# A change to a kernel

A Trainium2 kernel in raw Bass. Each change is traced through the code before it is run; then its result is given, and at the end why.

## The inputs

From the reference program:

~~~python
kernel_name = 'mk_adaln_ffn_d1_seqx_r2_032373'
_drawn_inputs = setup_inputs
def setup_inputs(seed: int=0):
    np.random.seed(seed)
    _w = jnp.asarray
    def _rec_inputs():
        import jax
        import jax.numpy as jnp
        _rk = jax.random.key(seed)
        x = -0.000125 + 0.9999 * jax.random.normal(jax.random.fold_in(_rk, 1), (2, 2048, 512), jnp.float32)
        _lenS = 2048 - jax.random.randint(jax.random.fold_in(_rk, 7), (2,), 0, max(1, 2048 // 4) + 1, jnp.int32)
        _lenS2 = 2048 - jax.random.randint(jax.random.fold_in(_rk, 8), (2,), 0, max(1, 2048 // 4) + 1, jnp.int32)
        cond_1024 = jax.random.uniform(jax.random.fold_in(_rk, 11), (2, 512), jnp.float32, 0.0, 0.999927)
        return (x, cond_1024)
    x, cond_1024 = _rec_inputs()
    def _L0_cond_setup():
        import jax, jax.numpy as jnp
        import numpy as np
        DT = 0.001
        key = jax.random.key(seed)
        k1, k2 = jax.random.split(key)
        inputs = jax.random.normal(k1, (16, 1024, 512), dtype=jnp.float32)
        initial_state = jax.random.uniform(k2, (16, 512), dtype=jnp.float32)
        return {'inputs': inputs, 'initial_state': initial_state}
    _L0_cond_all = _L0_cond_setup()
    _L0_cond_in = {k: v for k, v in _L0_cond_all.items() if k in ()}
    del _L0_cond_all
    def _L0_ffn_setup():
        import jax, jax.numpy as jnp
        import numpy as np
        B, S, D = (4, 1024, 512)
        N_EXPERTS, EXPERT_SIZE = (16, 128)
        WIDTH = N_EXPERTS * EXPERT_SIZE
        key = jax.random.key(seed)
        k_x, k_w1, k_w2, k_g = jax.random.split(key, 4)
        x = jax.random.normal(k_x, (B, S, D), dtype=jnp.float32)
        w1 = jax.random.normal(k_w1, (D, WIDTH), dtype=jnp.float32) / np.sqrt(D).astype(np.float32)
        b1 = jnp.zeros((WIDTH,), dtype=jnp.float32)
        w2 = jax.random.normal(k_w2, (WIDTH, D), dtype=jnp.float32) / np.sqrt(WIDTH).astype(np.float32)
        b2 = jnp.zeros((D,), dtype=jnp.float32)
        return {'x': x, 'w1': w1, 'b1': b1, 'w2': w2, 'b2': b2}
    _L0_ffn_all = _L0_ffn_setup()
    _L0_ffn_in = {k: v for k, v in _L0_ffn_all.items() if k in ('w1', 'b1', 'w2', 'b2')}
    del _L0_ffn_all
    return {'x': x, 'cond_1024': cond_1024, 'L0_ffn_w1': _L0_ffn_in['w1'], 'L0_ffn_b1': _L0_ffn_in['b1'], 'L0_ffn_w2': _L0_ffn_in['w2'], 'L0_ffn_b2': _L0_ffn_in['b2']}
def setup_inputs(seed=0):
    import zlib
    import numpy as np
    out = dict(_drawn_inputs(seed))
    spreads = {'L0_ffn_b1': (0.0, 0.8), 'L0_ffn_b2': (0.0, 0.8)}
    factors = {}
    for name, (base, spread) in spreads.items():
        noise = np.random.default_rng([zlib.crc32(name.encode()), seed]).standard_normal(out[name].shape)
        drawn = base * np.exp(spread * noise) if base else spread * noise
        out[name] = jnp.asarray(drawn.astype(out[name].dtype))
    for name, factor in factors.items():
        out[name] = (out[name] * factor).astype(out[name].dtype)
    return out
~~~

## The kernel

This version passes the check below.

~~~python
from contextlib import ExitStack
import numpy as np
import concourse.bass as bass
from concourse import mybir
ALU = mybir.AluOpType
ACT = mybir.ActivationFunctionType
AXIS = mybir.AxisListType
F32 = mybir.dt.float32
BF16 = mybir.dt.bfloat16
I32 = mybir.dt.int32
P = 128
DT = 0.001
PER_DT = float(np.float32(1.0 / float(np.float32(DT))))
def spike_ffn(nc, x, x_turned, cond, cond_cols, w1, w_pairs, b1_cols, b2, out):
    B, S, D = x.shape
    F = w1.shape[1]
    BLK = S // P
    DC = D // P
    FC = F // P
    SUP = P // BLK
    NE = B * DC
    ROWS = B * S
    XQ = 4
    TQ = BLK // XQ
    XH = 8
    TH = BLK // XH
    WQ = 4
    STRIP = 32
    STRIPS = P // STRIP
    WARM = 8
    FAR = 4.0 * ROWS
    NOT_FIRST = 1024.0
    assert BLK == 16 and SUP == 8 and D == 512 and B == 2 and F == 2048
    x_blk = x.rearrange("b (p t) d -> b p t d", t=BLK)
    out_blk = out.rearrange("b (p t) d -> b p t d", t=BLK)
    out_rows = out.rearrange("b s d -> (b s) d")
    x_rows = x.rearrange("b s d -> (b s) d")
    x_sixteen = x_turned.rearrange("b d (k t) -> (b d k) t", t=BLK)
    def piece(q):
        return slice(q * TQ, (q + 1) * TQ)
    with ExitStack() as ctx:
        def sb(name, shape, dt=F32):
            return ctx.enter_context(nc.sbuf_tensor(name, shape, dt))
        def sem(name):
            return ctx.enter_context(nc.semaphore(name))
        def psum(name):
            return ctx.enter_context(nc.psum_tensor(name, [P, 512], F32))
        x_sb = [sb(f"x_sb{b}", [P, BLK, D]) for b in range(B)]
        w_sb = sb("w_sb", [P, FC, 2, D])
        w1_sb = sb("w1_sb", [P, DC, F])
        total_two = [sb(f"total_two{b}", [P, TH, D]) for b in range(B)]
        total = [sb(f"total{b}", [P, D]) for b in range(B)]
        block_sum = sb("block_sum", [P, B, DC, P + 1])
        level1 = sb("level1", [P, D])
        level2 = sb("level2", [P, DC * SUP])
        level2_before = sb("level2_before", [P, DC, SUP + 1])
        under = [sb(f"under{b}", [P, DC, P + 1]) for b in range(B)]
        idle_base = sb("idle_base", [P, D])
        idle_row = sb("idle_row", [P, D])
        b2_row = sb("b2_row", [P, D])
        weigh = sb("weigh", [P, 7 * P], BF16)
        same = sb("same", [P, D], BF16)
        hot = sb("hot", [P, NE, P])
        spk_t = sb("spk_t", [P, DC, P])
        ident = sb("ident", [P, P])
        ident_dt = sb("ident_dt", [P, P])
        upper = sb("upper", [P, P])
        ones = sb("ones", [P, P])
        block_keep = sb("block_keep", [P, D], BF16)
        group_keep = sb("group_keep", [P, DC * SUP], BF16)
        token_keep = sb("token_keep", [P, DC * BLK], BF16)
        b1_col = sb("b1_col", [P, FC])
        relu_b1 = sb("relu_b1", [P, FC])
        minus_relu_b1 = sb("minus_relu_b1", [P, FC])
        start_c = sb("start_c", [P, NE])
        goal = sb("goal", [P, 2, NE])
        half_ulp = sb("half_ulp", [P, 2, NE])
        start_t = sb("start_t", [P, 2, NE])
        below = sb("below", [P, 2, NE])
        theta_p = sb("theta_p", [P, 2, NE])
        theta_q = sb("theta_q", [P, 2, NE])
        theta_c = sb("theta_c", [P, 2, NE])
        theta = sb("theta", [P, 2, NE])
        part_i = sb("part_i", [P, 1], I32)
        strip_i = sb("strip_i", [P, 1], I32)
        strip_first = sb("strip_first", [P, 1])
        slot_i = sb("slot_i", [P, P], I32)
        slot_name = sb("slot_name", [P, P])
        sixteen_i = sb("sixteen_i", [P, NE], I32)
        sixteen_f = sb("sixteen_f", [P, NE])
        blocks_under = sb("blocks_under", [P, NE])
        sum_at = sb("sum_at", [P, NE])
        block_at = sb("block_at", [P, NE])
        sixteen_at = sb("sixteen_at", [P, NE], I32)
        some = sb("some", [P, NE])
        valid = sb("valid", [P, NE])
        far = sb("far", [P, NE])
        token_base = sb("token_base", [P, NE])
        rates = sb("rates", [P, NE, BLK])
        climb = sb("climb", [P, NE, BLK])
        under_16 = sb("under_16", [P, NE, BLK])
        tokens_under = sb("tokens_under", [P, NE])
        token = sb("token", [P, NE])
        met = sb("met", [P, NE])
        is_first = sb("is_first", [P, NE])
        leads = sb("leads", [P, NE])
        single = sb("single", [P, NE])
        leads_run = sb("leads_run", [P, NE])
        slot = sb("slot", [P, NE])
        not_single = sb("not_single", [P, NE])
        to_single = sb("to_single", [P, NE], I32)
        none_far = sb("none_far", [P, 1])
        from_general = sb("from_general", [P, 1], I32)
        general_x = sb("general_x", [P, D])
        to_general = sb("to_general", [P, 1], I32)
        over_two = sb("over_two", [P, NE])
        under_zero = sb("under_zero", [P, NE])
        checks = sb("checks", [P, 2])
        check_sums = sb("check_sums", [P, 2])
        slot_row = sb("slot_row", [P, 1])
        slot_rows = sb("slot_rows", [P, B])
        diagonal = sb("diagonal", [P, P])
        crowd = sb("crowd", [P, 1])
        redo_f = sb("redo_f", [P, 1])
        redo_i = sb("redo_i", [P, 1], I32)
        table_hidden = w_sb[:, :, 0, :]
        w2_sb = w_sb[:, :, 1, :]
        hidden = [w_sb[:, m // 4, 0, m % 4 * P:(m % 4 + 1) * P] for m in range(FC)]
        table_row = [w_sb[:, 4 + c, 0, :] for c in range(DC)]
        new_row = w_sb[:, 8, 0, :]
        again = x_sb[0]
        own_x = again[:, 0, :]
        own_run = again[:, 1, :]
        own_before = again[:, 2, :]
        own_after = again[:, 3, :]
        own_init = again[:, 4:6, :]
        old_floor = again[:, 6, :]
        end_floor = again[:, 7, :]
        own_floor = again[:, 8, :]
        own_near = again[:, 9, :].bitcast(I32)
        own_spk = again[:, 10, :]
        own_row = again[:, 11, :]
        own_rate = again[:, 12, :]
        own_at = sb("own_at", [P, 1])
        own_at_i = sb("own_at_i", [P, 1], I32)
        own_token = sb("own_token", [P, 1])
        is_last = sb("is_last", [P, 1])
        ps_turn = psum("ps_turn")
        ps_met = psum("ps_met")
        ps_small = psum("ps_small")
        ps_idle = psum("ps_idle")
        ps_table = [psum(f"ps_table{c}") for c in range(DC)]
        ps_spread = [ps_met, ps_turn]
        ps_slots = ps_met
        ps_hidden = [ps_turn, ps_small]
        ps_out = ps_idle
        x_in = [[sem(f"x_in{b}_{h}") for h in range(XH)] for b in range(B)]
        w_in = [sem(f"w_in{m}") for m in range(FC)]
        w2_first_in = sem("w2_first_in")
        w1_in = [sem(f"w1_in{i}") for i in range(WQ)]
        start_in = sem("start_in")
        b1_in = sem("b1_in")
        b2_in = sem("b2_in")
        const_ready = sem("const_ready")
        ones_ready = sem("ones_ready")
        pool_step = sem("pool_step")
        dve_step = sem("dve_step")
        act_step = sem("act_step")
        scaled_ready = sem("scaled_ready")
        b1_ready = sem("b1_ready")
        table_hidden_ready = sem("table_hidden_ready")
        table_summed = sem("table_summed")
        table_rows_ready = sem("table_rows_ready")
        totals_ready = sem("totals_ready")
        totals_turned = sem("totals_turned")
        sums_ready = sem("sums_ready")
        sixteen_listed = sem("sixteen_listed")
        sixteen_got = [sem(f"sixteen_got{b}") for b in range(B)]
        token_ready = sem("token_ready")
        token_spread = sem("token_spread")
        met_counted = sem("met_counted")
        leads_ready = sem("leads_ready")
        leads_before = sem("leads_before")
        slot_ready = sem("slot_ready")
        hot_ready = sem("hot_ready")
        slots_found = sem("slots_found")
        singles_listed = sem("singles_listed")
        general_listed = sem("general_listed")
        general_got = sem("general_got")
        odd_ready = sem("odd_ready")
        redo_ready = sem("redo_ready")
        strip_first_ready = sem("strip_first_ready")
        strips_summed = sem("strips_summed")
        strips_copied = sem("strips_copied")
        idle_summed = sem("idle_summed")
        idle_copied = sem("idle_copied")
        idle_ready = sem("idle_ready")
        idle_added = [[sem(f"idle_added{b}_{q}") for q in range(XQ)] for b in range(B)]
        idle_stored = [sem(f"idle_stored{b}") for b in range(B)]
        spk_ready = sem("spk_ready")
        hidden_summed = sem("hidden_summed")
        hidden_ready = sem("hidden_ready")
        out_summed = sem("out_summed")
        row_ready = sem("row_ready")
        singles_scattered = sem("singles_scattered")
        general_scattered = sem("general_scattered")
        again_init_in = sem("again_init_in")
        again_turned = sem("again_turned")
        again_at_ready = sem("again_at_ready")
        again_got = sem("again_got")
        again_spk_ready = sem("again_spk_ready")
        again_spk_turned = sem("again_spk_turned")
        again_spk_copied = sem("again_spk_copied")
        again_hidden_summed = sem("again_hidden_summed")
        again_hidden_ready = sem("again_hidden_ready")
        again_out_summed = sem("again_out_summed")
        again_row_ready = sem("again_row_ready")
        again_scattered = sem("again_scattered")
        passed = sem("passed")
        loop_step = sem("loop_step")
        def over(ap, n):
            return ap.rearrange("p (t o) -> p t o", o=1).to_broadcast([P, ap.shape[1], n])
        def along(ap, m):
            return ap.rearrange("p (o k) -> p o k", o=1).to_broadcast([P, m, ap.shape[1]])
        def own(b):
            return slice(b * DC, (b + 1) * DC)
        def redo_count(eng):
            return eng.value_load(redo_i[0:1, 0:1], min_val=1, max_val=BLK + 1)
        block = ctx.enter_context(nc.Block())
        @block.sync
        def _(sp):
            def load_pair(m):
                sp.dma_start(w_sb[:, m, :, :], w_pairs[m * P:(m + 1) * P, :, :]).then_inc(w_in[m], 16)
            def load_x(h):
                b, half = h // XH, h % XH
                tokens = slice(half * TH, (half + 1) * TH)
                sp.dma_start(x_sb[b][:, tokens, :], x_blk[b, :, tokens, :]).then_inc(x_in[b][half], 16)
            sp.dma_start(w_sb[:, 0, 0, :], w_pairs[0:P, 0, :]).then_inc(w_in[0], 16)
            sp.dma_start(w_sb[:, 0, 1, :], w_pairs[0:P, 1, :]).then_inc(w2_first_in, 16)
            load_pair(1)
            sp.dma_start(start_c[:, :], cond_cols).then_inc(start_in, 16)
            load_x(0)
            load_pair(2)
            load_x(1)
            load_x(2)
            for m in range(3, FC):
                load_pair(m)
                for h in (2 * m - 3, 2 * m - 2):
                    if h < B * XH:
                        load_x(h)
            sp.dma_start(b2_row[:, :], b2.rearrange("(o d) -> o d", o=1).to_broadcast([P, D])).then_inc(b2_in, 16)
            for i in range(WQ):
                part = slice(i * (F // WQ), (i + 1) * (F // WQ))
                sp.dma_start(w1_sb[:, :, part], w1.rearrange("(c p) f -> p c f", p=P)[:, :, part]).then_inc(w1_in[i], 16)
            def store_idle(b, q):
                sp.wait_ge(idle_added[b][q], 1)
                sp.dma_start(out_blk[b, :, piece(q), :], x_sb[b][:, piece(q), :]).then_inc(idle_stored[b], 16)
            for b in range(B):
                for q in range(XQ):
                    store_idle(b, q)
            for b in range(B):
                sp.wait_ge(idle_stored[b], 16 * XQ)
        @block.gpsimd
        def _(pool):
            steps = [0]
            def chain(ins):
                steps[0] += 1
                ins.then_inc(pool_step, 1)
                pool.wait_ge(pool_step, steps[0])
            chain(pool.memset(ones[:, :], 1.0))
            pool.sem_inc(ones_ready, 1)
            chain(pool.memset(ident[:, :], 0.0))
            chain(pool.memset(ident_dt[:, :], 0.0))
            chain(pool.memset(weigh[:, :], NOT_FIRST))
            pool.affine_select(out=ident[:, :], in_=ident[:, :], compare_op=ALU.not_equal, fill=1.0, base=0,
                               pattern=[[-1, P]], channel_multiplier=1).then_inc(const_ready, 1)
            pool.affine_select(out=ident_dt[:, :], in_=ident_dt[:, :], compare_op=ALU.not_equal, fill=DT, base=0,
                               pattern=[[-1, P]], channel_multiplier=1).then_inc(const_ready, 1)
            pool.affine_select(out=upper[:, :], in_=ones[:, :], compare_op=ALU.is_gt, fill=0.0, base=0,
                               pattern=[[1, P]], channel_multiplier=-1).then_inc(const_ready, 1)
            pool.iota(part_i[:, :], pattern=[[1, 1]], base=0, channel_multiplier=1).then_inc(const_ready, 1)
            pool.iota(slot_i[:, :], pattern=[[1, P]], base=1, channel_multiplier=0).then_inc(const_ready, 1)
            pool.iota(sixteen_i[:, :], pattern=[[P * P, NE]], base=0, channel_multiplier=P).then_inc(const_ready, 1)
            pool.affine_select(out=weigh[:, :], in_=weigh[:, :], compare_op=ALU.is_gt, fill=1.0, base=3 * P,
                               pattern=[[-1, 7 * P]], channel_multiplier=1).then_inc(const_ready, 1)
            last_row = pool.to_reg(ROWS - 1)
            for b in range(B):
                pool.wait_ge(sixteen_listed, b + 1)
                for c in range(DC):
                    col = b * DC + c
                    pool.indirect_dma_start(out=rates[:, col, :], out_offset=None, in_=x_sixteen,
                                            in_offset=bass.IndirectOffsetOnAxis(ap=sixteen_at[:, col:col + 1], axis=0)
                                            ).then_inc(sixteen_got[b], 16)
            def add_row(to, row):
                pool.indirect_dma_start(out=out_rows, out_offset=bass.IndirectOffsetOnAxis(ap=to, axis=0),
                                        in_=row, in_offset=None, bounds_check=last_row, oob_is_err=False,
                                        compute_op=ALU.add).then_inc(singles_scattered, 16)
            pool.wait_ge(singles_listed, 1)
            for b in range(B):
                if b == 1:
                    pool.wait_ge(general_listed, 1)
                    pool.indirect_dma_start(out=general_x[:, :], out_offset=None, in_=x_rows,
                                            in_offset=bass.IndirectOffsetOnAxis(ap=from_general[:, :], axis=0)
                                            ).then_inc(general_got, 16)
                pool.wait_ge(idle_stored[b], 16 * XQ)
                for c in range(DC):
                    col = b * DC + c
                    pool.wait_ge(table_rows_ready, c + 1)
                    add_row(to_single[:, col:col + 1], table_row[c])
            pool.wait_ge(redo_ready, 1)
            redo = redo_count(pool)
            pool.wait_ge(row_ready, 1)
            pool.indirect_dma_start(out=out_rows, out_offset=bass.IndirectOffsetOnAxis(ap=to_general[:, :], axis=0),
                                    in_=new_row, in_offset=None, bounds_check=last_row, oob_is_err=False
                                    ).then_inc(general_scattered, 16)
            with pool.If(redo > 1):
                pool.wait_ge(singles_scattered, 16 * NE)
                pool.wait_ge(general_scattered, 16)
                pool.dma_start(own_init, cond.rearrange("(o b) d -> o b d", o=1).to_broadcast([P, B, D])).then_inc(
                    again_init_in, 16)
                for b in range(B):
                    with pool.Fori(1, redo) as tile:
                        pool.wait_ge(again_at_ready, tile + b * BLK)
                        pool.sem_inc(passed, 1)
                        pool.indirect_dma_start(out=own_x, out_offset=None, in_=x_rows,
                                                in_offset=bass.IndirectOffsetOnAxis(ap=own_at_i[:, :], axis=0)
                                                ).then_inc(again_got, 16)
                        pool.wait_ge(again_row_ready, tile + b * BLK)
                        pool.sem_inc(passed, 1)
                        pool.indirect_dma_start(out=out_rows,
                                                out_offset=bass.IndirectOffsetOnAxis(ap=own_at_i[:, :], axis=0),
                                                in_=own_row, in_offset=None, bounds_check=last_row,
                                                oob_is_err=False).then_inc(again_scattered, 16)
                        pool.wait_ge(again_scattered, tile * 16 + b * BLK * 16)
                        pool.sem_inc(passed, 1)
                    pool.sem_inc(passed, 1)
                pool.sem_inc(passed, 1)
            pool.wait_ge(singles_scattered, 16 * NE)
            pool.wait_ge(general_scattered, 16)
        @block.scalar
        def _(act):
            steps = [0]
            def chain(ins):
                steps[0] += 1
                ins.then_inc(act_step, 1)
                act.wait_ge(act_step, steps[0])
            act.dma_start(b1_col[:, :], b1_cols).then_inc(b1_in, 16)
            def table_chunk(m, part):
                act.wait_ge(w_in[m], 16)
                weights = table_hidden[:, m, part]
                chain(act.activation(weights, weights, ACT.Relu, bias=b1_col[:, m:m + 1], scale=PER_DT))
                act.activation(weights, weights, ACT.Identity, bias=minus_relu_b1[:, m:m + 1]).then_inc(table_hidden_ready, 1)
            act.wait_ge(b1_in, 16)
            act.activation(relu_b1[:, :], b1_col[:, :], ACT.Relu).then_inc(b1_ready, 1)
            act.wait_ge(b1_ready, 1)
            act.activation(minus_relu_b1[:, :], relu_b1[:, :], ACT.Copy, scale=-1.0).then_inc(b1_ready, 1)
            act.wait_ge(b1_ready, 2)
            for c in range(DC):
                table_chunk(0, slice(c * P, (c + 1) * P))
            for half in range(2):
                table_chunk(1, slice(half * 2 * P, (half + 1) * 2 * P))
            for m in range(2, FC):
                table_chunk(m, slice(0, D))
            act.wait_ge(strips_summed, 1)
            act.activation(idle_base[:, :], ps_idle[:, :], ACT.Copy).then_inc(strips_copied, 1)
            act.wait_ge(idle_summed, 1)
            act.activation(idle_base[:, :], ps_idle[:, :], ACT.Copy).then_inc(idle_copied, 1)
            def relu_hidden(m, summed, count, ready):
                act.wait_ge(summed, count)
                act.activation(hidden[m], ps_hidden[m % 2][:, 0:P], ACT.Relu,
                               bias=b1_col[:, m:m + 1], scale=PER_DT).then_inc(ready, 1)
            for m in range(FC):
                relu_hidden(m, hidden_summed, m + 1, hidden_ready)
                if 1 <= m <= DC:
                    act.activation(table_row[m - 1], ps_table[m - 1][:, :], ACT.Copy).then_inc(table_rows_ready, 1)
            act.wait_ge(redo_ready, 1)
            redo = redo_count(act)
            with act.If(redo > 1):
                for b in range(B):
                    with act.Fori(1, redo) as tile:
                        act.wait_ge(again_spk_turned, tile + b * BLK)
                        act.activation(spk_t[:, :, :], ps_small[:, :].rearrange("p (c k) -> p c k", c=DC),
                                       ACT.Copy).then_inc(again_spk_copied, 1)
                        for m in range(FC):
                            relu_hidden(m, again_hidden_summed, tile * FC + (b * BLK * FC - FC + m + 1),
                                        again_hidden_ready)
                    act.sem_inc(passed, 1)
                act.sem_inc(passed, 1)
            act.sem_inc(passed, 1)
        @block.vector
        def _(dve):
            steps = [0]
            def chain(ins):
                steps[0] += 1
                ins.then_inc(dve_step, 1)
                dve.wait_ge(dve_step, steps[0])
            dve.memset(block_keep[:, :], 1.0)
            dve.memset(token_keep[:, :], 1.0)
            chain(dve.memset(group_keep[:, :], 1.0))
            dve.memset(block_keep[:, :].rearrange("p (g k) -> p g k", k=BLK)[:, :, 0:1], 0.0)
            dve.memset(token_keep[:, :].rearrange("p (g k) -> p g k", k=BLK)[:, :, 0:1], 0.0)
            dve.memset(group_keep[:, :].rearrange("p (c g) -> p c g", g=SUP)[:, :, 0:1], 0.0)
            dve.memset(level2_before[:, :, 0:1], 0.0)
            for n in range(2):
                dve.memset(goal[:, n, :], n + 1.0)
                dve.memset(half_ulp[:, n, :], (n + 1.0) * 2.0 ** -25)
            chain(dve.memset(block_sum[:, :, :, 0:1], 0.0))
            def rise_levels():
                dve.wait_ge(start_in, 16)
                chain(dve.tensor_copy(start_t[:, :, :], along(start_c[:, :], 2)))
                chain(dve.tensor_tensor(below[:, :, :], start_t[:, :, :], goal[:, :, :], ALU.subtract))
                chain(dve.tensor_tensor(below[:, :, :], below[:, :, :], half_ulp[:, :, :], ALU.add))
                dve.tensor_scalar(theta_p[:, :, :], below[:, :, :], -(1.0 - 2.0 ** -24), None, ALU.mult)
                chain(dve.tensor_scalar(theta_q[:, :, :], below[:, :, :], -1.0, None, ALU.mult))
                chain(dve.scalar_tensor_tensor(out=theta[:, :, :], in0=theta_q[:, :, :], scalar=2.0 ** -24 * (1 + 2.0 ** -10),
                                               in1=theta_q[:, :, :], op0=ALU.mult, op1=ALU.add))
                for guess in (theta_q, theta_p):
                    chain(dve.tensor_tensor(theta_c[:, :, :], guess[:, :, :], start_t[:, :, :], ALU.add))
                    chain(dve.tensor_tensor(theta_c[:, :, :], theta_c[:, :, :], goal[:, :, :], ALU.is_ge))
                    chain(dve.copy_predicated(theta[:, :, :], theta_c[:, :, :].bitcast(I32), guess[:, :, :]))
            def names():
                dve.wait_ge(const_ready, 6)
                chain(dve.tensor_copy(slot_name[:, :], slot_i[:, :]))
                chain(dve.tensor_copy(sixteen_f[:, :], sixteen_i[:, :]))
                chain(dve.tensor_scalar(strip_i[:, :], part_i[:, :], STRIP - 1, None, ALU.bitwise_and))
                dve.tensor_scalar(strip_first[:, :], strip_i[:, :], 0.0, None, ALU.is_equal).then_inc(strip_first_ready, 1)
            def block_totals(b, begin, end):
                for h in range(begin, end):
                    dve.wait_ge(x_in[b][h], 16)
                    tokens = x_sb[b][:, h * TH:(h + 1) * TH, :]
                    if h == 0:
                        chain(dve.tensor_scalar(total_two[b][:, :, :], tokens, 0.0, None, ALU.max))
                    else:
                        chain(dve.scalar_tensor_tensor(out=total_two[b][:, :, :], in0=tokens, scalar=0.0,
                                                       in1=total_two[b][:, :, :], op0=ALU.max, op1=ALU.add))
                if end == XH:
                    dve.tensor_tensor(total[b][:, :], total_two[b][:, 0, :], total_two[b][:, 1, :], ALU.add).then_inc(
                        totals_ready, 1)
            def block_sums(b):
                dve.wait_ge(totals_turned, b + 1)
                chain(dve.tensor_tensor_scan(level1[:, :], block_keep[:, :], ps_turn[:, :], 0.0, ALU.mult, ALU.add))
                groups = level1[:, :].rearrange("p (c k) -> p c k", k=BLK)
                chain(dve.tensor_tensor_scan(level2[:, :], group_keep[:, :], groups[:, :, BLK - 1], 0.0,
                                             ALU.mult, ALU.add))
                chain(dve.tensor_copy(level2_before[:, :, 1:SUP + 1], level2[:, :].rearrange("p (c g) -> p c g", g=SUP)))
                chain(dve.tensor_tensor(
                    block_sum[:, b, :, 1:P + 1].rearrange("p c (g k) -> p c g k", k=BLK),
                    level1[:, :].rearrange("p (c g k) -> p c g k", g=SUP, k=BLK),
                    level2_before[:, :, 0:SUP].rearrange("p c (g o) -> p c g o", o=1).to_broadcast([P, DC, SUP, BLK]),
                    ALU.add))
                dve.sem_inc(sums_ready, 1)
            def find_blocks(b):
                mine = own(b)
                chain(dve.tensor_tensor(under[b][:, :, :], block_sum[:, b, :, :], over(theta[:, 0, mine], P + 1), ALU.is_lt))
                chain(dve.tensor_reduce(blocks_under[:, mine], under[b][:, :, :], AXIS.X, ALU.add))
                chain(dve.tensor_scalar(block_at[:, mine], blocks_under[:, mine], -1.0, 0.0, ALU.add, ALU.max))
                dve.scalar_tensor_tensor(out=sixteen_at[:, mine], in0=block_at[:, mine], scalar=float(P - 1),
                                         in1=sixteen_f[:, mine], op0=ALU.min, op1=ALU.add).then_inc(sixteen_listed, 1)
            def find_bases(b):
                mine = own(b)
                chain(dve.tensor_scalar(some[:, mine], blocks_under[:, mine], 0.5, None, ALU.is_gt))
                chain(dve.tensor_tensor(under[b][:, :, :], under[b][:, :, :], block_sum[:, b, :, :], ALU.mult))
                chain(dve.scalar_tensor_tensor(out=valid[:, mine], in0=blocks_under[:, mine], scalar=P + 0.5,
                                               in1=some[:, mine], op0=ALU.is_lt, op1=ALU.mult))
                chain(dve.tensor_reduce(sum_at[:, mine], under[b][:, :, :], AXIS.X, ALU.max))
                chain(dve.tensor_scalar(far[:, mine], valid[:, mine], -FAR, FAR + 1.0 + b * S, ALU.mult, ALU.add))
                chain(dve.scalar_tensor_tensor(out=token_base[:, mine], in0=block_at[:, mine], scalar=float(BLK),
                                               in1=far[:, mine], op0=ALU.mult, op1=ALU.add))
            def find_tokens(b):
                mine = own(b)
                flat = rates[:, mine, :].rearrange("p e t -> p (e t)")
                dve.wait_ge(sixteen_got[b], 16 * DC)
                chain(dve.tensor_scalar(flat, flat, 0.0, DT, ALU.max, ALU.mult))
                chain(dve.tensor_tensor_scan(climb[:, mine, :].rearrange("p e t -> p (e t)"), token_keep[:, :], flat, 0.0,
                                             ALU.mult, ALU.add))
                chain(dve.tensor_tensor(climb[:, mine, :], climb[:, mine, :], over(sum_at[:, mine], BLK), ALU.add))
                chain(dve.tensor_tensor(under_16[:, mine, :], climb[:, mine, :], over(theta[:, 0, mine], BLK), ALU.is_lt))
                chain(dve.tensor_reduce(tokens_under[:, mine], under_16[:, mine, :], AXIS.X, ALU.add))
                chain(dve.scalar_tensor_tensor(out=token[:, mine], in0=tokens_under[:, mine], scalar=BLK - 1.0,
                                               in1=token_base[:, mine], op0=ALU.min, op1=ALU.add))
                dve.sem_inc(token_ready, 1)
            def count_met(b):
                dve.wait_ge(token_spread, b + 1)
                dve.wait_ge(const_ready, 7)
                for c in range(DC):
                    col = b * DC + c
                    chain(dve.scalar_tensor_tensor(out=same[:, :], in0=ps_spread[b][:, :], scalar=token[:, col:col + 1],
                                                   in1=weigh[:, (3 - c) * P:(7 - c) * P], op0=ALU.is_equal, op1=ALU.mult,
                                                   accum_out=met[:, col:col + 1]))
                dve.sem_inc(met_counted, 1)
            def find_leads(b):
                mine = own(b)
                chain(dve.scalar_tensor_tensor(out=is_first[:, mine], in0=met[:, mine], scalar=NOT_FIRST - 0.5,
                                               in1=valid[:, mine], op0=ALU.is_lt, op1=ALU.mult))
                chain(dve.scalar_tensor_tensor(out=leads[:, mine], in0=met[:, mine], scalar=1.5,
                                               in1=is_first[:, mine], op0=ALU.is_gt, op1=ALU.mult))
                chain(dve.tensor_tensor_scan(leads_run[:, mine], ones[:, 0:DC], leads[:, mine], 0.0, ALU.mult, ALU.add))
                dve.sem_inc(leads_ready, 1)
            def find_slots(b):
                mine = own(b)
                dve.wait_ge(leads_before, b + 1)
                chain(dve.scalar_tensor_tensor(out=slot[:, mine], in0=leads_run[:, mine], scalar=ps_small[:, b:b + 1],
                                               in1=leads[:, mine], op0=ALU.add, op1=ALU.mult))
                chain(dve.tensor_tensor(hot[:, mine, :], over(slot[:, mine], P), along(slot_name[:, :], DC), ALU.is_equal))
                dve.sem_inc(hot_ready, 1)
                if b == B - 1:
                    chain(dve.tensor_copy(check_sums[:, :], ps_small[:, B:B + 2]))
            def list_singles():
                chain(dve.tensor_tensor(single[:, :], is_first[:, :], leads[:, :], ALU.subtract))
                chain(dve.tensor_scalar(not_single[:, :], single[:, :], -FAR, FAR - 1.0, ALU.mult, ALU.add))
                dve.tensor_tensor(to_single[:, :], token[:, :], not_single[:, :], ALU.add).then_inc(singles_listed, 1)
            def first_spikes():
                dve.wait_ge(slots_found, 1)
                chain(dve.tensor_tensor(spk_t[:, :, :], over(token[:, own(0)], P), along(ps_slots[:, 0:P], DC), ALU.is_equal))
            def second_spikes():
                dve.wait_ge(slots_found, 2)
                for c in range(DC):
                    last = dve.scalar_tensor_tensor(out=spk_t[:, c, :], in0=ps_slots[:, P:2 * P],
                                                    scalar=token[:, DC + c:DC + c + 1], in1=spk_t[:, c, :],
                                                    op0=ALU.is_equal, op1=ALU.add)
                    if c < DC - 1:
                        last.then_inc(dve_step, 1)
                steps[0] += DC - 1
                last.then_inc(spk_ready, 1)
            def find_odd():
                dve.tensor_tensor(over_two[:, :].rearrange("p (b c) -> p b c", b=B), block_sum[:, :, :, P],
                                  theta[:, 1, :].rearrange("p (b c) -> p b c", b=B), ALU.is_ge)
                chain(dve.tensor_scalar(under_zero[:, :], start_c[:, :], 0.0, None, ALU.is_lt))
                chain(dve.tensor_tensor(over_two[:, :], over_two[:, :], under_zero[:, :], ALU.add))
                chain(dve.tensor_reduce(checks[:, 1:2], over_two[:, :], AXIS.X, ALU.add))
            def count_crowd():
                chain(dve.tensor_tensor(checks[:, 0:1], leads_run[:, DC - 1:DC], leads_run[:, NE - 1:NE], ALU.add))
                dve.sem_inc(odd_ready, 1)
            def list_general():
                for b in range(B):
                    chain(dve.scalar_tensor_tensor(out=diagonal[:, :], in0=ps_slots[:, b * P:(b + 1) * P], scalar=1.0,
                                                   in1=ident[:, :], op0=ALU.mult, op1=ALU.mult, accum_out=slot_rows[:, b:b + 1]))
                chain(dve.tensor_tensor(slot_row[:, :], slot_rows[:, 0:1], slot_rows[:, 1:2], ALU.add))
                chain(dve.tensor_scalar(none_far[:, :], slot_row[:, :], 0.5, FAR, ALU.is_lt, ALU.mult))
                dve.tensor_scalar(from_general[:, :], slot_row[:, :], -1.0, 0.0, ALU.add, ALU.max)
                dve.scalar_tensor_tensor(out=to_general[:, :], in0=slot_row[:, :], scalar=-1.0, in1=none_far[:, :],
                                         op0=ALU.add, op1=ALU.add).then_inc(general_listed, 1)
            def judge():
                chain(dve.tensor_scalar(crowd[:, :], check_sums[:, 0:1], P + 0.5, None, ALU.is_gt))
                chain(dve.tensor_tensor(redo_f[:, :], check_sums[:, 1:2], crowd[:, :], ALU.add))
                chain(dve.tensor_scalar(redo_f[:, :], redo_f[:, :], 0.5, float(BLK), ALU.is_gt, ALU.mult))
                dve.tensor_scalar(redo_i[:, :], redo_f[:, :], 1.0, None, ALU.add).then_inc(redo_ready, 1)
            def finish_idle_row():
                dve.wait_ge(idle_copied, 1)
                dve.wait_ge(b2_in, 16)
                dve.tensor_tensor(idle_row[:, :], b2_row[:, :], idle_base[:, :], ALU.add).then_inc(idle_ready, 1)
            def add_idle(b, q):
                dve.wait_ge(idle_ready, 1)
                tokens = x_sb[b][:, piece(q), :]
                dve.tensor_tensor(tokens, tokens, along(idle_row[:, :], TQ), ALU.add).then_inc(idle_added[b][q], 1)
            rise_levels()
            names()
            block_totals(0, 0, XH)
            block_totals(1, 0, 2)
            block_sums(0)
            find_blocks(0)
            block_totals(1, 2, XH)
            find_bases(0)
            block_sums(1)
            find_blocks(1)
            find_tokens(0)
            find_bases(1)
            count_met(0)
            find_leads(0)
            find_odd()
            find_tokens(1)
            find_slots(0)
            count_met(1)
            find_leads(1)
            count_crowd()
            finish_idle_row()
            first_spikes()
            find_slots(1)
            add_idle(0, 0)
            second_spikes()
            for q in range(1, XQ):
                add_idle(0, q)
            list_singles()
            for q in range(XQ):
                add_idle(1, q)
            list_general()
            judge()
            dve.wait_ge(general_got, 16)
            chain(dve.tensor_tensor(general_x[:, :], general_x[:, :], b2_row[:, :], ALU.add))
            dve.wait_ge(out_summed, 1)
            dve.tensor_tensor(new_row, ps_out[:, :], general_x[:, :], ALU.add).then_inc(row_ready, 1)
            def loop_chain(ins):
                ins.then_inc(loop_step, 1)
                dve.wait_ge(loop_step, 1)
                dve.sem_clear(loop_step)
            def round_down(to, sums):
                loop_chain(dve.tensor_copy(own_near, sums))
                loop_chain(dve.tensor_tensor(to, own_near, sums, ALU.is_gt))
                loop_chain(dve.tensor_tensor(to, own_near, to, ALU.subtract))
            def again_spikes(b, tile):
                dve.sem_inc(again_at_ready, 1)
                dve.wait_ge(again_got, tile * 16 + b * BLK * 16)
                loop_chain(dve.tensor_scalar(own_rate, own_x, 0.0, DT, ALU.max, ALU.mult))
                loop_chain(dve.tensor_tensor(own_run, own_run, own_rate, ALU.add))
                loop_chain(dve.tensor_tensor(own_rate, own_run, own_before, ALU.add))
                loop_chain(dve.tensor_tensor(own_rate, own_rate, own_init[:, b, :], ALU.add))
                round_down(own_floor, own_rate)
                loop_chain(dve.tensor_tensor(own_floor, own_floor, end_floor, ALU.min))
                loop_chain(dve.tensor_tensor(own_rate, end_floor, own_floor, ALU.subtract))
                loop_chain(dve.scalar_tensor_tensor(out=own_floor, in0=own_rate, scalar=is_last[:, 0:1], in1=own_floor,
                                                    op0=ALU.mult, op1=ALU.add))
                loop_chain(dve.tensor_tensor(own_spk, own_floor, old_floor, ALU.subtract))
                dve.sem_inc(again_spk_ready, 1)
                loop_chain(dve.tensor_copy(old_floor, own_floor))
                loop_chain(dve.tensor_scalar(own_token[:, :], own_token[:, :], 1.0, None, ALU.add))
                loop_chain(dve.tensor_scalar(is_last[:, :], own_token[:, :], BLK - 1.0, None, ALU.is_equal))
                dve.wait_ge(again_out_summed, tile + b * BLK)
                loop_chain(dve.tensor_tensor(own_row, ps_out[:, :], b2_row[:, :], ALU.add))
                loop_chain(dve.tensor_tensor(own_row, own_row, own_x, ALU.add))
                dve.sem_inc(again_row_ready, 1)
                dve.wait_ge(again_scattered, tile * 16 + b * BLK * 16)
                loop_chain(dve.tensor_scalar(own_at[:, :], own_at[:, :], 1.0, None, ALU.add))
                loop_chain(dve.tensor_copy(own_at_i[:, :], own_at[:, :]))
            dve.wait_ge(redo_ready, 1)
            redo = redo_count(dve)
            for b in range(B):
                dve.wait_ge(idle_stored[b], 16 * XQ)
            with dve.If(redo > 1):
                dve.wait_ge(again_init_in, 16)
                for b in range(B):
                    dve.wait_ge(again_turned, b + 1)
                    loop_chain(dve.tensor_copy(own_before, ps_turn[:, :]))
                    loop_chain(dve.tensor_copy(own_after, ps_met[:, :]))
                    loop_chain(dve.tensor_tensor(own_rate, own_before, own_init[:, b, :], ALU.add))
                    round_down(old_floor, own_rate)
                    loop_chain(dve.tensor_tensor(own_rate, own_after, own_init[:, b, :], ALU.add))
                    round_down(end_floor, own_rate)
                    loop_chain(dve.memset(own_run, 0.0))
                    loop_chain(dve.memset(own_token[:, :], 0.0))
                    loop_chain(dve.memset(is_last[:, :], 0.0))
                    loop_chain(dve.tensor_scalar(own_at[:, :], part_i[:, :], float(BLK), float(b * S), ALU.mult, ALU.add))
                    loop_chain(dve.tensor_copy(own_at_i[:, :], own_at[:, :]))
                    with dve.Fori(1, redo) as tile:
                        again_spikes(b, tile)
                    dve.sem_inc(passed, 1)
                dve.sem_inc(passed, 1)
            dve.sem_inc(passed, 1)
        @block.tensor
        def _(pe):
            def parts_ready(m, end):
                if m == 0:
                    return end
                return DC + (end + 1) // 2 if m == 1 else DC + m + 1
            def table_part(m, begin, end):
                pe.wait_ge(table_hidden_ready, parts_ready(m, end))
                if m == 0:
                    pe.wait_ge(w2_first_in, 16)
                for c in range(begin, end):
                    last = pe.matmul(ps_table[c][:, :], table_hidden[:, m, c * P:(c + 1) * P], w2_sb[:, m, :],
                                     start=(m == 0), stop=(m == FC - 1))
                if end == DC:
                    last.then_inc(table_summed, 1)
            def table_chunk(m):
                table_part(m, 0, DC)
            def add_strips(begin, end):
                pe.wait_ge(b1_ready, 1)
                for m in range(begin, end):
                    pe.wait_ge(w_in[m] if m > 0 else w2_first_in, 16)
                    strip = slice(m % STRIPS * STRIP, (m % STRIPS + 1) * STRIP)
                    last = pe.matmul(ps_idle[strip, :], relu_b1[:, m:m + 1].to_broadcast([P, STRIP]), w2_sb[:, m, :],
                                     start=(m < STRIPS), stop=(m >= FC - STRIPS))
                if end == FC:
                    last.then_inc(strips_summed, 1)
            def join_strips():
                pe.wait_ge(strips_copied, 1)
                pe.wait_ge(strip_first_ready, 1)
                pe.matmul(ps_idle[:, :], strip_first[:, 0:1].to_broadcast([P, P]), idle_base[:, :],
                          start=True, stop=True).then_inc(idle_summed, 1)
            def turn_totals(b):
                pe.wait_ge(totals_ready, b + 1)
                if b > 0:
                    pe.wait_ge(sums_ready, b)
                else:
                    pe.wait_ge(const_ready, 2)
                for c in range(DC):
                    last = pe.matmul(ps_turn[:, c * P:(c + 1) * P], total[b][:, c * P:(c + 1) * P], ident_dt[:, :],
                                     start=True, stop=True)
                last.then_inc(totals_turned, 1)
            def spread_tokens(b):
                pe.wait_ge(token_ready, b + 1)
                if b > 0:
                    pe.wait_ge(sums_ready, B)
                for c in range(DC):
                    col = b * DC + c
                    last = pe.transpose(ps_spread[b][:, c * P:(c + 1) * P], token[:, col:col + 1].to_broadcast([P, P]), ident[:, :])
                last.then_inc(token_spread, 1)
            def count_leads(b):
                pe.wait_ge(leads_ready, b + 1)
                pe.wait_ge(const_ready, 3)
                last = pe.matmul(ps_small[:, b:b + 1], upper[:, :], leads_run[:, (b + 1) * DC - 1:(b + 1) * DC],
                                 start=True, stop=(b == 0))
                if b > 0:
                    pe.matmul(ps_small[:, b:b + 1], ones[:, :], leads_run[:, DC - 1:DC], start=False, stop=True)
                    pe.wait_ge(odd_ready, 1)
                    last = pe.matmul(ps_small[:, B:B + 2], ones[:, :], checks[:, :], start=True, stop=True)
                last.then_inc(leads_before, 1)
            def find_slots(b):
                pe.wait_ge(hot_ready, b + 1)
                if b == 0:
                    pe.wait_ge(met_counted, 1)
                for c in range(DC):
                    col = b * DC + c
                    last = pe.matmul(ps_slots[:, b * P:(b + 1) * P], token[:, col:col + 1].to_broadcast([P, P]),
                                     hot[:, col, :], start=(c == 0), stop=(c == DC - 1))
                last.then_inc(slots_found, 1)
            def first_layer(ready, base):
                for m in range(FC):
                    if m >= 2:
                        pe.wait_ge(ready, base + m - 1)
                    for c in range(DC):
                        last = pe.matmul(ps_hidden[m % 2][:, 0:P], w1_sb[:, c, m * P:(m + 1) * P],
                                         spk_t[:, c, :], start=(c == 0), stop=(c == DC - 1))
                    yield last
            def second_layer(ready, base):
                for m in range(FC):
                    pe.wait_ge(ready, base + m + 1)
                    last = pe.matmul(ps_out[:, :], hidden[m], w2_sb[:, m, :], start=(m == 0), stop=(m == FC - 1))
                return last
            pe.wait_ge(ones_ready, 1)
            for _ in range(WARM):
                pe.matmul(ps_small[:, 0:P], ones[:, :], ones[:, :], start=True, stop=True)
            for c in range(DC):
                table_part(0, c, c + 1)
            table_part(1, 0, 2)
            table_part(1, 2, DC)
            for m in range(2, 4):
                table_chunk(m)
            add_strips(0, 4)
            table_chunk(4)
            table_part(5, 0, 3)
            turn_totals(0)
            table_part(5, 3, DC)
            table_chunk(6)
            table_chunk(7)
            add_strips(4, 8)
            table_chunk(8)
            table_part(9, 0, 2)
            turn_totals(1)
            table_part(9, 2, DC)
            table_chunk(10)
            table_part(11, 0, 3)
            spread_tokens(0)
            add_strips(8, FC)
            table_part(11, 3, DC)
            table_part(12, 0, 1)
            join_strips()
            table_part(12, 1, 3)
            count_leads(0)
            table_part(12, 3, DC)
            table_part(13, 0, 1)
            spread_tokens(1)
            table_part(13, 1, 2)
            find_slots(0)
            table_part(13, 2, DC)
            table_part(14, 0, 2)
            count_leads(1)
            table_part(14, 2, DC)
            find_slots(1)
            table_chunk(15)
            pe.wait_ge(spk_ready, 1)
            for i in range(WQ):
                pe.wait_ge(w1_in[i], 16)
            for last in first_layer(hidden_ready, 0):
                last.then_inc(hidden_summed, 1)
            pe.wait_ge(idle_copied, 1)
            second_layer(hidden_ready, 0).then_inc(out_summed, 1)
            pe.wait_ge(redo_ready, 1)
            redo = redo_count(pe)
            with pe.If(redo > 1):
                pe.wait_ge(row_ready, 1)
                for b in range(B):
                    for c in range(DC):
                        pe.transpose(ps_turn[:, c * P:(c + 1) * P], block_sum[:, b, c, 0:P], ident[:, :])
                    for c in range(DC):
                        last = pe.transpose(ps_met[:, c * P:(c + 1) * P], block_sum[:, b, c, 1:P + 1], ident[:, :])
                    last.then_inc(again_turned, 1)
                    with pe.Fori(1, redo) as tile:
                        pe.wait_ge(again_spk_ready, tile + b * BLK)
                        for c in range(DC):
                            last = pe.transpose(ps_small[:, c * P:(c + 1) * P], own_spk[:, c * P:(c + 1) * P], ident[:, :])
                        last.then_inc(again_spk_turned, 1)
                        pe.wait_ge(again_spk_copied, tile + b * BLK)
                        base = tile * FC + (b * BLK * FC - FC)
                        for last in first_layer(again_hidden_ready, base):
                            last.then_inc(again_hidden_summed, 1)
                        second_layer(again_hidden_ready, base).then_inc(again_out_summed, 1)
                    pe.sem_inc(passed, 1)
                pe.sem_inc(passed, 1)
            pe.sem_inc(passed, 1)
def kernel(**inputs):
    import concourse.bacc as bacc
    from concourse.bass_utils import run_bass_kernel_spmd
    nc = bacc.Bacc("TRN2", target_bir_lowering=False, num_devices=1)
    x, cond, w1, b1, w2, b2 = (np.asarray(inputs[n]) for n in (
        "x", "cond_1024", "L0_ffn_w1", "L0_ffn_b1", "L0_ffn_w2", "L0_ffn_b2"))
    B, S, D = x.shape
    layouts = {
        "x": x,
        "x_turned": x.transpose(0, 2, 1),
        "cond": cond,
        "cond_cols": cond.reshape(B, D // P, P).transpose(2, 0, 1).reshape(P, -1),
        "w1": w1,
        "w_pairs": np.stack([w1.T, w2], axis=1),
        "b1_cols": b1.reshape(-1, P).T,
        "b2": b2,
    }
    arrays, args = {}, []
    for name, value in layouts.items():
        a = np.ascontiguousarray(value)
        arrays[f"in_{name}"] = a
        args.append(nc.dram_tensor(f"in_{name}", a.shape, mybir.dt.from_np(a.dtype), kind="ExternalInput").ap())
    out = nc.dram_tensor("out", (B, S, D), mybir.dt.float32, kind="ExternalOutput").ap()
    spike_ffn(nc, *args, out)
    r = run_bass_kernel_spmd(nc, [arrays], core_ids=[0])
    return r.results[0]["out"]
~~~

## The check

Each version is built for the chip and then run in the instruction-level simulator with its race detector on. The run must end, and the outputs must be finite and agree with the reference within bounds. A version can fail by a data race, a semaphore race, a deadlock, NaN or inf, wrong values, a read of memory that it has not written, or a refusal by the build. The simulator fills memory that was never written with NaN and refuses most reads of bytes that still belong to an earlier tile. The race detector takes semaphore waits and drains, with what follows from them, as order. Queue order serves between TensorE's matmuls and transposes, except in the row-tile case below; on another engine it does not order a compute instruction's write after an earlier compute instruction's read, whatever the distance. It also counts as data races, when nothing orders them, two engines on one PSUM bank and 32-partition quadrant, reads included; two matmuls from different row tiles of one tiling mode into one bank and quadrant; and two Pool instructions in which different Q7 cores both read or both write the same 16 partitions, the cores being counted from each operand's start partition. A wait on an engine's compute instruction covers its earlier compute instructions. Most reads of SBUF or PSUM bytes last written under another tensor's name are refused, padding included.

## Change 1, to the kernel above

~~~diff
--- before.py
+++ after.py
@@ -153,7 +153,7 @@
         ps_spread = [ps_met, ps_turn]
         ps_slots = ps_met
         ps_hidden = [ps_turn, ps_small]
-        ps_out = ps_idle
+        ps_out = ps_table[0]
         x_in = [[sem(f"x_in{b}_{h}") for h in range(XH)] for b in range(B)]
         w_in = [sem(f"w_in{m}") for m in range(FC)]
         w2_first_in = sem("w2_first_in")
@@ -295,6 +295,14 @@
                 pool.indirect_dma_start(out=out_rows, out_offset=bass.IndirectOffsetOnAxis(ap=to, axis=0),
                                         in_=row, in_offset=None, bounds_check=last_row, oob_is_err=False,
                                         compute_op=ALU.add).then_inc(singles_scattered, 16)
+            def add_idle(b, q):
+                pool.wait_ge(idle_copied, 1)
+                for t in range(q * TQ, (q + 1) * TQ):
+                    last = pool.tensor_tensor(x_sb[b][:, t, :], x_sb[b][:, t, :], idle_row[:, :], ALU.add)
+                last.then_inc(idle_added[b][q], 1)
+            pool.wait_ge(spk_ready, 1)
+            add_idle(0, XQ - 1)
+            add_idle(1, XQ - 1)
             pool.wait_ge(singles_listed, 1)
             for b in range(B):
                 if b == 1:
@@ -363,8 +371,8 @@
                 table_chunk(m, slice(0, D))
             act.wait_ge(strips_summed, 1)
             act.activation(idle_base[:, :], ps_idle[:, :], ACT.Copy).then_inc(strips_copied, 1)
-            act.wait_ge(idle_summed, 1)
-            act.activation(idle_base[:, :], ps_idle[:, :], ACT.Copy).then_inc(idle_copied, 1)
+            act.wait_ge(idle_ready, 1)
+            act.activation(idle_row[:, :], ps_idle[:, :], ACT.Copy).then_inc(idle_copied, 1)
             def relu_hidden(m, summed, count, ready):
                 act.wait_ge(summed, count)
                 act.activation(hidden[m], ps_hidden[m % 2][:, 0:P], ACT.Relu,
@@ -546,13 +554,13 @@
                 chain(dve.tensor_scalar(redo_f[:, :], redo_f[:, :], 0.5, float(BLK), ALU.is_gt, ALU.mult))
                 dve.tensor_scalar(redo_i[:, :], redo_f[:, :], 1.0, None, ALU.add).then_inc(redo_ready, 1)
             def finish_idle_row():
+                dve.wait_ge(idle_summed, 1)
+                dve.wait_ge(b2_in, 16)
+                dve.tensor_tensor(ps_idle[:, :], ps_idle[:, :], b2_row[:, :], ALU.add).then_inc(idle_ready, 1)
+            def add_idle(b, q):
                 dve.wait_ge(idle_copied, 1)
-                dve.wait_ge(b2_in, 16)
-                dve.tensor_tensor(idle_row[:, :], b2_row[:, :], idle_base[:, :], ALU.add).then_inc(idle_ready, 1)
-            def add_idle(b, q):
-                dve.wait_ge(idle_ready, 1)
                 tokens = x_sb[b][:, piece(q), :]
-                dve.tensor_tensor(tokens, tokens, along(idle_row[:, :], TQ), ALU.add).then_inc(idle_added[b][q], 1)
+                dve.tensor_tensor(tokens, tokens, along(ps_idle[:, :], TQ), ALU.add).then_inc(idle_added[b][q], 1)
             rise_levels()
             names()
             block_totals(0, 0, XH)
@@ -578,11 +586,11 @@
             find_slots(1)
             add_idle(0, 0)
             second_spikes()
-            for q in range(1, XQ):
+            for q in range(1, XQ - 1):
                 add_idle(0, q)
+            for q in range(XQ - 1):
+                add_idle(1, q)
             list_singles()
-            for q in range(XQ):
-                add_idle(1, q)
             list_general()
             judge()
             dve.wait_ge(general_got, 16)
@@ -772,7 +780,7 @@
                 pe.wait_ge(w1_in[i], 16)
             for last in first_layer(hidden_ready, 0):
                 last.then_inc(hidden_summed, 1)
-            pe.wait_ge(idle_copied, 1)
+            pe.wait_ge(table_rows_ready, 1)
             second_layer(hidden_ready, 0).then_inc(out_summed, 1)
             pe.wait_ge(redo_ready, 1)
             redo = redo_count(pe)
~~~

### Trace

1. The diff, hunk by hunk.
 - `ps_out = ps_table[0]`: the second layer's output moves to another PSUM bank.
 - Pool gains `add_idle`, a wait on `spk_ready`, and piece q=3 of both batches: reads `idle_row` and `x_sb`, writes `x_sb`, increments `idle_added[b][3]`.
 - ACT's second copy waits `idle_ready` and writes `idle_row` instead of `idle_base`.
 - `finish_idle_row` on DVE adds `b2_row` into `ps_idle` in place; DVE's `add_idle` waits `idle_copied` and reads `ps_idle`.
 - DVE does q=0..2 of each batch; `list_singles` moves behind batch 1's pieces.
 - PE waits `table_rows_ready` 1 before the second layer instead of `idle_copied`.

2. `ps_out` on `ps_table[0]`: can the second layer's `start=(m == 0)` destroy the table before it is copied? ACT runs m=0 (relu), then m=1 (relu, then `table_row[0]` from `ps_table[0]`, `table_rows_ready` = 1). PE's `pe.wait_ge(table_rows_ready, 1)` stands before `second_layer`. The copies of `ps_table[1..3]` read other banks: each PSUM tensor is [128, 512] fp32, 2 KiB, one bank; eight tensors fill eight banks. ACT's copy itself follows `hidden_summed` 2, which covers the earlier table matmuls on PE. DVE reads `ps_out` after `out_summed` 1. Closed on both sides.

3. Could that new PE wait close a cycle? First layer m=2 needs `hidden_ready` 1, and m=15 needs 14; ACT supplies these without needing the second layer. At m=1 ACT needs `hidden_summed` 2, posted in the first layer. PE finishes all 16 first-layer groups before the new wait. No cycle.

4. The new idle chain. `add_strips` ends with `strips_summed`; ACT copies `ps_idle` to `idle_base`, `strips_copied`; PE's `join_strips` rewrites `ps_idle`, `idle_summed` 1. DVE now waits `idle_summed` 1 and `b2_in` 16, then `dve.tensor_tensor(ps_idle, ps_idle, b2_row, ALU.add)`. One PSUM input and a 4-byte PSUM write, which the Trainium skill's PSUM page allows VectorE. The old ACT read precedes it through `strips_copied` and the join. `idle_ready` 1 releases ACT, which reads the sum into `idle_row` and posts `idle_copied` 1. Only then does DVE's `add_idle` read the bank.

5. Do ACT and DVE meet on that bank? DVE's write completes before `idle_ready`; ACT's read completes before `idle_copied`; DVE's six later reads stand behind it. Between them DVE runs `first_spikes` and `find_slots(1)`, on `ps_met` and `ps_small`. PE never touches `ps_idle` after the join, because `ps_out` has left it. DVE's own read after write is ordered by the round trip `idle_ready` to ACT to `idle_copied`.

6. Could ACT waiting for DVE at `idle_ready` block something DVE needs? Before `finish_idle_row` DVE needs `token_spread` 2, `leads_before` 1 and gathers from Pool. PE reaches these using `table_hidden_ready` values, all posted by ACT before its `strips_summed` wait, plus `strips_copied`, posted before the `idle_ready` wait. For instance `table_part(13, 0, 1)` needs DC + 14 = 18; ACT posts 4 + 2 + 14 = 20 in all. Nothing of ACT's after `idle_ready` is needed. `b2_in` comes from SP loads queued ahead of any store wait. No cycle.

7. The operand `along(ps_idle[:, :], TQ)`: [128, 4, 512] with a zero middle step, against `tokens` of [128, 4, 512]. `tokens` is in SBUF, so there is one PSUM tensor input. Shapes agree.

8. Pool's new work: q=3, so t = 12, 13, 14, 15 for b=0 and b=1, eight adds over [128, 512]. All operands are SBUF; `idle_row` is SBUF, not `ps_idle`, so the rule that GpSimd cannot touch PSUM holds. Every operand starts at partition 0, so each Q7 core stays on its own 16 partitions, and no two instructions write the same columns.

9. Are `x_sb` reads and loads ordered before Pool's writes? `block_totals` on DVE waits each `x_in` and reads `x_sb` in chained instructions. `spk_ready` is posted by a later DVE instruction, and a wait on it covers earlier DVE work and, through the `x_in` waits, the loads. `idle_copied` orders ACT's write of `idle_row` before Pool reads it. DVE's pieces cover t = 0..11, Pool's 12..15, so they are disjoint.

10. Does one increment per four Pool adds suffice? `last.then_inc(idle_added[b][q], 1)` sits on t=15, and a wait on an engine's compute instruction covers its earlier compute instructions. SP waits value 1, and each of the eight `idle_added` semaphores gets exactly one increment: six from DVE, two from Pool. `idle_stored[b]` still reaches 64.

11. Pool's blocking position: all eight gathers are issued before `pool.wait_ge(spk_ready, 1)`. DVE needs only those from Pool before `second_spikes`; its next need is `general_got`, after `list_singles` and `list_general`. Pool then meets `singles_listed`, `idle_stored[0]` 64 (its own q=3 already done), `general_listed`. DVE posts all of them without waiting on Pool in between. This closes.

12. The moved `list_singles` reads `is_first`, `leads` and `token`, chained earlier and untouched by `add_idle`. On the redo path, `again` reuses `x_sb[0]`, rows 12 included, which Pool now wrote; DVE waits `idle_stored[b]` 64 first. In-loop `ps_out` writes follow `row_ready`, after DVE's earlier read.

13. Values: `ps_idle + b2` is the same single fp32 addition, and ACT's Copy to `idle_row` carries fp32, so both adders use one row. All 16 tokens per block get it once.

14. The riskiest access is the shared `ps_idle` bank between DVE and ACT, closed by `act.wait_ge(idle_ready, 1)` and `dve.wait_ge(idle_copied, 1)`; next is PE's overwrite of `ps_table[0]`, closed by `pe.wait_ge(table_rows_ready, 1)`. No fault was found, so the forecast is a pass.

Verdict before the run: it passes the check (chance of passing: 90 in 100).

### Result

The version passed the check. It also gave the right result on a Trainium2 chip.

## Why change 1 passed

A near version failed with a data race:

~~~text
PsumBankConflict: PSUM bank conflict (core 0): DVE READ(ps_idle) and the earlier Activation READ(ps_idle) both use PSUM bank 3, partitions 0-31, and nothing orders them: the earlier instruction is Activation instruction #45 and engine DVE is only synchronized with Activation instructions through #44.
Prior Instruction I-352 : ACT Activation wait:S[idle_ready]>=1 out=[dt.float32@idle_row_set:[[512, 128], [1, 512]]] in=[dt.float32@ps_idle_set:[[512, 128], [1, 512]], 0, 1, 0] func=ActivationFunctionType.Copy  update:S[idle_copied]++1
[cut]
~~~

From that version to this one:

~~~diff
--- before.py
+++ after.py
@@ -559,5 +559,5 @@
                 dve.tensor_tensor(ps_idle[:, :], ps_idle[:, :], b2_row[:, :], ALU.add).then_inc(idle_ready, 1)
             def add_idle(b, q):
-                dve.wait_ge(idle_ready, 1)
+                dve.wait_ge(idle_copied, 1)
                 tokens = x_sb[b][:, piece(q), :]
                 dve.tensor_tensor(tokens, tokens, along(ps_idle[:, :], TQ), ALU.add).then_inc(idle_added[b][q], 1)
~~~

The easiest place to break is the PSUM bank of `ps_idle`. Once DVE has added `b2_row` there, two engines read it: ACT in `act.activation(idle_row[:, :], ps_idle[:, :], ACT.Copy)` and DVE in `along(ps_idle[:, :], TQ)`. Both only read, yet the check counts two engines on one bank and quadrant, reads included. The Trainium skill's PSUM page likewise lists ScalarE read with VectorE read as a `PSUM_COLLISION`.

The line that keeps it right is `dve.wait_ge(idle_copied, 1)` in `add_idle`: ACT's copy posts `idle_copied` itself, so DVE reads only after that copy has completed.

The near version waited on `idle_ready`, which DVE's own in-place add posts. That wait releases ACT and DVE together. The message names the pair: DVE READ(ps_idle) against Activation READ(ps_idle) in bank 3, the prior instruction being I-352, the `idle_row` copy, with DVE synchronized only through Activation #44. The DVE instruction's id is cut; it is likely the first `add_idle(0, 0)`.

The other risks also close. PE's overwrite of `ps_table[0]` waits `table_rows_ready` 1, and Pool reads the SBUF `idle_row` after `idle_copied`.

The version also gave the right result on the chip. The near version on a chip: not run.

The trace in hindsight. The forecast was right. Step 5 decided it: it places ACT's read before `idle_copied` and DVE's six later reads behind that, which is the pair in the near version's message.

Step 11 is false in two phrases. After naming `singles_listed`, `idle_stored[0]` and `general_listed` it says "DVE posts all of them". DVE posts `singles_listed` and `general_listed`; `idle_stored[0]` is raised by SP's four stores in `store_idle`, 16 each, to 64. Those stores wait on three DVE pieces and Pool's own q=3, which Pool has issued by then, so no cycle follows. Its "DVE needs only those from Pool" also leaves out `const_ready`, on which DVE waits for 6 in `names` and 7 in `count_met`; Pool posts all seven before its gathers, so this is harmless too.

The recounts of steps 3, 6, 8 and 10 hold. The result settles the deadlock doubts of steps 3, 6 and 11 for the run made. No step rested on left-out lines.

To carry over. When a change lets a second engine read a PSUM bank in place, check that its wait covers the other engine's read, directly or through another engine, and not only the write that feeds both, because two reads of one bank and quadrant also conflict.
